# Retuned schedule of the sparse attention pipeline: row-scan lookahead, list deal and load points, the ScalarE/VectorE split of gathered slots, and the order of ScalarE's prepare step

A Trainium2 kernel in raw Bass, reviewed for correctness before it was run.

## The reference

~~~python
import numpy as np
import jax
import jax.numpy as jnp
def _softmax(x, axis=-1):
    return jax.nn.softmax(x, axis=axis)
def _gelu(x):
    return jax.nn.gelu(x, approximate=True)
def _silu(x):
    return jax.nn.silu(x)
def _sigmoid(x):
    return jax.nn.sigmoid(x)
def _layernorm(x, axis=-1, eps=1e-5):
    m = jnp.mean(x, axis=axis, keepdims=True)
    v = jnp.var(x, axis=axis, keepdims=True)
    return (x - m) / jnp.sqrt(v + eps)
def _scatter_add(tgt, idx, src, axis=0):
    return tgt.at[idx].add(src)
def _segment_sum(src, seg, n):
    return jax.ops.segment_sum(src, seg, n)
kernel_name = 'mk_adj_preln_d1_adj_256_b18c82'
def setup_inputs(seed: int = 0):
    np.random.seed(seed)
    _w = jnp.asarray
    def _rec_inputs():
        import jax
        import jax.numpy as jnp
        _gk = jax.random.key(seed)
        x = -0.000929 + 1 * jax.random.normal(jax.random.fold_in(_gk, 1), (8192, 256), jnp.float32)
        _w = (1.0 + jnp.arange(8192, dtype=jnp.float32)) ** -0.5
        _w = _w / _w.mean()
        _pij = jnp.clip(0.00195312 * _w[:, None] * _w[None, :], 0.0, 1.0)
        _a = jax.random.uniform(jax.random.fold_in(_gk, 2), (8192, 8192)) < _pij
        _a = jnp.logical_or(_a, jnp.eye(8192, dtype=bool))
        _af = _a.astype(jnp.float32)
        _af = _af * jax.random.uniform(jax.random.fold_in(_gk, 3), (8192, 8192), jnp.float32, 0.05, 1)
        adj = _af
        return x, adj
    x, adj = _rec_inputs()
    def _L0_gnn_setup():
        import jax, jax.numpy as jnp
        import numpy as np
        N = 4096
        IN = 256
        H = 8
        D = 32
        ALPHA = 0.2
        key = jax.random.key(seed)
        ks = jax.random.split(key, 9)
        xav = lambda k, sh: jax.random.normal(k, sh, jnp.float32) * np.float32(np.sqrt(2.0 / (sh[0] + sh[-1])))
        return {'x': jax.random.normal(ks[0], (N, IN), jnp.float32), 'adj_matrix': jax.random.uniform(ks[1], (N, N), jnp.float32), 'W': xav(ks[2], (H * D, IN)), 'We': xav(ks[3], (H, 1)), 'be': jnp.zeros((H,), jnp.float32), 'a_src': xav(ks[4], (H, D)), 'a_dst': xav(ks[5], (H, D)), 'Wr': xav(ks[6], (H * D, IN)), 'br': jnp.zeros((H * D,), jnp.float32)}
    _L0_gnn_all = _L0_gnn_setup()
    _L0_gnn_in = {k: v for k, v in _L0_gnn_all.items() if k in ('W', 'We', 'be', 'a_src', 'a_dst', 'Wr', 'br', )}
    del _L0_gnn_all
    return {
        "x": x,
        "adj": adj,
        "L0_gnn_W": _L0_gnn_in["W"],
        "L0_gnn_We": _L0_gnn_in["We"],
        "L0_gnn_be": _L0_gnn_in["be"],
        "L0_gnn_a_src": _L0_gnn_in["a_src"],
        "L0_gnn_a_dst": _L0_gnn_in["a_dst"],
        "L0_gnn_Wr": _L0_gnn_in["Wr"],
        "L0_gnn_br": _L0_gnn_in["br"],
    }
def reference(x, adj, L0_gnn_W, L0_gnn_We, L0_gnn_be, L0_gnn_a_src, L0_gnn_a_dst, L0_gnn_Wr, L0_gnn_br):
    import jax
    import jax.numpy as jnp
    def _L0_gnn_ref(x, adj_matrix, W, We, be, a_src, a_dst, Wr, br):
        import jax, jax.numpy as jnp
        import numpy as np
        N = 4096
        IN = 256
        H = 8
        D = 32
        ALPHA = 0.2
        n = x.shape[0]
        h = (x @ W.T).reshape(n, H, D)
        s_src = jnp.einsum('nhd,hd->nh', h, a_src)
        s_dst = jnp.einsum('nhd,hd->nh', h, a_dst)
        attn = s_src[:, None, :] + s_dst[None, :, :]
        attn = attn + adj_matrix[:, :, None] * We[:, 0] + be
        mask = (adj_matrix > 0)[:, :, None]
        attn = jnp.where(mask, attn, -jnp.inf)
        attn = jax.nn.leaky_relu(attn, ALPHA)
        attn = jax.nn.softmax(attn, axis=1)
        h_out = jnp.einsum('ijh,jhd->ihd', attn, h).reshape(n, H * D)
        return h_out + x @ Wr.T + br
    h = jnp.maximum(_layernorm(x, axis=-1), 0.0)
    x = x + _L0_gnn_ref(h, adj, L0_gnn_W, L0_gnn_We, L0_gnn_be, L0_gnn_a_src, L0_gnn_a_dst, L0_gnn_Wr, L0_gnn_br)
    return x
_drawn_inputs = setup_inputs
def setup_inputs(seed=0):
    import zlib
    import numpy as np
    out = dict(_drawn_inputs(seed))
    spreads = {'L0_gnn_be': (0.0, 2.0), 'L0_gnn_br': (0.0, 0.1)}
    factors = {'L0_gnn_We': 2.95, 'L0_gnn_a_src': 2.996}
    for name, (base, spread) in spreads.items():
        noise = np.random.default_rng([zlib.crc32(name.encode()), seed]).standard_normal(out[name].shape)
        drawn = base * np.exp(spread * noise) if base else spread * noise
        out[name] = jnp.asarray(drawn.astype(out[name].dtype))
    for name, factor in factors.items():
        out[name] = (out[name] * factor).astype(out[name].dtype)
    return out
~~~

## The kernel before

This version passed the check below.

Parts that the change does not touch are left out, as marked.

~~~python
from contextlib import ExitStack
import numpy as np
import concourse.bass as bass
from concourse import mybir
ALU = mybir.AluOpType
ACT = mybir.ActivationFunctionType
F32 = mybir.dt.float32
U32 = mybir.dt.uint32
I32 = mybir.dt.int32
AX_X = mybir.AxisListType.X
P = 128
N = 8192
IN = 256
H = 8
D = 32
HD = H * D
TILES = N // P
UNITS = TILES // 2
ROW = HD + H
ALPHA = 0.2
EPS = 1e-5
NEG = -1e30
PAD = 8
JBITS = 17
LOW = (1 << JBITS) - 1
GSLOTS = 86
LANES = 4
PIECES = 8
PIECE = N // PIECES
FIRST = 1
HEAD = 9
WINDOWS = (((0, 8, 16),), ((8, 24, 8),), ((24, 48, 4), (48, 64, 2)), ((64, 128, 2),))
WINDOW_AT = ((0, 6144), (1, 6144), (0, 0), (1, 0))
WINDOW_K = (60, 37, 29, 22)
WINDOW_SEGS = (
    (0, 8, 16, 24, 32, 41, 50, 60, 70, 80, 91, 105, 119, 134, 149, 167, 186, 205, 226, 249, 272, 299, 326, 355, 386, 418,
     453, 491, 530, 571, 615, 661, 711, 765, 823, 888, 965, 992),
    (0, 8, 17, 29, 43, 60, 79, 100, 123, 158, 195, 234, 275, 317, 362, 424, 486, 551, 619, 704, 791, 881, 989, 1100, 1230,
     1359, 1513, 1676, 1853, 1920),
    (0, 8, 20, 33, 51, 75, 101, 131, 164, 201, 241, 284, 331, 382, 436, 493, 572, 657, 747, 841, 938, 1039, 1141, 1246,
     1353, 1467, 1605, 1745, 1894, 2046, 2213, 2380, 2555, 2772, 2990, 3212, 3441, 3701, 3965, 4235, 4509, 4795, 5085,
     5379, 5681, 5987, 6144),
    (0, 10, 28, 53, 78, 111, 155, 206, 263, 327, 399, 475, 560, 652, 750, 852, 962, 1080, 1201, 1333, 1472, 1615, 1764,
     1920, 2149, 2390, 2632, 2886, 3147, 3410, 3683, 3958, 4246, 4534, 4829, 5132, 5445, 5765, 6085, 6144))
WINDOW_EXACT = (4, 1, 1, 0)
NV = len(WINDOWS)
PARTS = max(n for rows in WINDOWS for _, _, n in rows)
ML = 2 * H
GROUPS = ((1, (75, 48, 39)),
          (4, (50, 32, 28, 24)),
          (8, (36, 26, 24, 22, 20, 18, 17, 15)),
          (16, (29, 20, 18, 16, 15, 14, 13, 11)),
          (24, (25, 17, 15, 14, 13, 12, 11, 9)),
          (32, (22, 15, 14, 13, 12, 11, 10, 8)),
          (40, (23, 15, 13, 12, 10, 9, 8, 7)),
          (48, (23, 13, 12, 11, 10, 9, 8, 7)),
          (56, (20, 13, 11, 10, 9, 8, 7, 6)))
SEGS = {1: (35, 2.3), 2: (26, 2.0), 3: (19, 2.0), 4: (17, 1.9), 8: (14, 2.1), 14: (12, 1.8), 16: (9, 2.0), 24: (9, 2.1), 32: (7, 2.0),
        48: (7, 1.6)}
FOUND = (7, 9, 10, 11, 14, 16, 18, 20, 21, 22)
LEAD = 13
LISTS = (WINDOW_K,) + tuple(ks for _, ks in GROUPS)
GMAX = max(len(ks) for ks in LISTS)
KLIST = max(ks[0] for ks in LISTS)
KMAX = 8 * (KLIST // 8 + 1)
VMAX = 8 * max([n for n, _ in SEGS.values()] + [len(b) - 1 for b in WINDOW_SEGS])
WIDE = max(len(ks) * (HEAD + 2 * ks[0]) for ks in LISTS)
VALID = max(len(ks) * ks[0] for ks in LISTS)
RANKS = max(len(ks) * (ks[0] + 1) for ks in LISTS)
OUTS = 4
LATE = 3
GROUP = 8
HALF = N // 2
class Source:
    def __init__(self, c, t, group, place):
        self.c, self.t, self.K, self.group, self.place = c, t, group.K, group, place
        self.rounds = self.K // 8 + 1
        if t is None:
            self.bounds, self.exact = WINDOW_SEGS[place], WINDOW_EXACT[place]
            self.buf, self.col = WINDOW_AT[place]
        else:
            self.shape = SEGS[max(a for a in SEGS if a <= t)]
            self.bounds, self.exact = segments(*self.shape), 0
            self.buf, self.col = c % 2, 0
        self.segs = len(self.bounds) - 1
    def windows(self):
        p = 0
        for r0, r1, n in WINDOWS[self.place]:
            for w in range(n):
                yield p, r0, r1, N * w * w // (n * n), N * (w + 1) * (w + 1) // (n * n)
                p += r1 - r0
class Unit:
    def __init__(self, u, K, group, place):
        self.u, self.K, self.group, self.place = u, K, group, place
        self.partial = group.t0 is None
        self.act_slots = K // 2 if K < 18 else 10 if K < 20 or K > 38 else 14 if K < 32 else 16
        self.parts = 2 if K < 30 else 3 if K < 40 else 8
    def dve_parts(self):
        n = self.K - self.act_slots
        cuts = [n * i // self.parts for i in range(self.parts + 1)]
        return list(zip(cuts[:-1], cuts[1:]))
    def slots(self, lo, hi):
        at, n = (self.ring + lo) % GSLOTS, hi - lo
        first = min(n, GSLOTS - at)
        return [(lo, at, first)] + ([(lo + first, 0, n - first)] if n > first else [])
    def slot(self, k):
        return self.slots(k, k + 1)[0][1]
class Group:
    def __init__(self, g, t0, ks, first):
        self.g, self.t0, self.ks, self.n, self.K = g, t0, ks, len(ks), ks[0]
        self.W, self.D = HEAD + 2 * ks[0], ks[0] + 1
        self.first, self.listed = first, first + self.n
def plan():
    sources, units, groups = [], [], []
    for g, (t0, ks) in enumerate(((None, WINDOW_K),) + GROUPS):
        group = Group(g, t0, ks, len(units))
        groups.append(group)
        for i, K in enumerate(ks):
            sources.append(Source(len(sources), None if t0 is None else t0 + i, group, i))
            units.append(Unit(len(units), K, group, i))
    found = [FOUND[u] if u < len(FOUND) else min(len(sources), u + LEAD) for u in range(len(units))]
    for group in groups[1:]:
        group.ranked_at = min(u for u in range(len(units)) if found[u] >= group.listed)
        group.placed_at = group.ranked_at + 1
        group.dealt_after = min(max(group.placed_at + 1, group.first - 3), group.first - 1)
        group.loaded_after = min(group.dealt_after + 1, group.first - 1)
        assert group.placed_at < group.dealt_after <= group.loaded_after < group.first
    groups[0].deal_seq, groups[0].load_seq = 0, NV
    at, owner, part_sums, acts, issued = 0, [None] * GSLOTS, 0, 0, NV + 1
    for un in units:
        un.ring = at
        un.free_at = [owner[un.slot(k)] for k in range(un.K)]
        un.parts_before, un.act_before = part_sums, acts
        for n, (lo, hi) in enumerate(un.dve_parts()):
            for k in range(lo, hi):
                owner[un.slot(k)] = ("part_sum", part_sums + n + 1)
        for k in range(un.K - un.act_slots, un.K):
            owner[un.slot(k)] = ("tile_sum", un.u + 1)
        part_sums += un.parts
        acts += un.act_slots
        at = (at + un.K) % GSLOTS
        un.gather_seq = issued
        issued += un.K
        if un.u >= LATE:
            done = units[un.u - LATE]
            done.store_seq = issued
            issued += 2 if done.partial else 1
        for group in groups[1:]:
            if group.dealt_after == un.u:
                group.deal_seq = issued
                issued += group.n
            if group.loaded_after == un.u:
                group.load_seq = issued
                issued += 1
    for un in units[-LATE:]:
        un.store_seq = issued
        issued += 1
    return sources, units, groups, found, issued
def segments(n, power):
    bounds = [0]
    for s in range(1, n + 1):
        bounds.append(max(bounds[-1] + 8, int(round(N * (s / n) ** power))))
    return bounds
def gat_kernel(nc, x, adj, W, We, be, a_src, a_dst, Wr, br, out):
    table = nc.dram_tensor("table", (N + PAD, ROW), F32, kind="Internal").ap()
    resid = nc.dram_tensor("resid", (N, HD), F32, kind="Internal").ap()
    dst_rows = nc.dram_tensor("dst_rows", (H, N), F32, kind="Internal").ap()
    own_scores = nc.dram_tensor("own_scores", (P, H), F32, kind="Internal").ap()
    part_out = nc.dram_tensor("part_out", (NV * P, HD), F32, kind="Internal").ap()
    part_ml = nc.dram_tensor("part_ml", (NV * P, ML), F32, kind="Internal").ap()
    with ExitStack() as ctx:
        sources, units, groups, found, issued = plan()
        lists = [nc.dram_tensor(f"lists{group.g}", (group.n * P, group.W), F32, kind="Internal").ap() for group in groups]
        def sb(name, shape, dt=F32):
            return ctx.enter_context(nc.sbuf_tensor(name, shape, dt))
        def sem(name):
            return ctx.enter_context(nc.semaphore(name))
        banks = ctx.enter_context(nc.psum_tensor("banks", [P, 8, 512], F32))
# ... lines 179 to 203 left out
        stage, dealt = (arena[:, GSLOTS * ROW + i * 2 * WIDE:GSLOTS * ROW + (i + 1) * 2 * WIDE].rearrange(
            "p (b w) -> p b w", b=2) for i in range(2))
        work = sb("work", [P, max(5 * VMAX + 4 * KMAX, 2 * TILES * D)])
        val8, idx8, jpad, key_lo, key_hi = (work[:, i * VMAX:(i + 1) * VMAX] for i in range(5))
        idx8, jpad, key_lo, key_hi = (w.bitcast(U32) for w in (idx8, jpad, key_lo, key_hi))
# ... lines 209 to 215 left out
        def spare(width):
            left[0] += width
            assert left[0] <= 2 * TILES * D
            return work[:, left[0] - width:left[0]]
        numbers = spare(KLIST + 1)
        limits = spare(len(LISTS) * (KLIST + 1)).rearrange("p (g d) -> p g d", d=KLIST + 1)
        valid = spare(VALID)
        degree = sb("degree", [P, GMAX])
# ... lines 224 to 253 left out
        br_all = part(HD)
        window_base = [part(8 * so.segs) for so in sources[:NV]]
        window_u = part(NV).bitcast(U32)
        window_no, window_sq, row_no, steps3 = (part(n) for n in (NV, NV, 1, 8))
# ... lines 258 to 261 left out
        sdev = part(4 * 2).rearrange("p (u b) -> p u b", u=4)
        assert at[0] <= GSLOTS * ROW
        bias_m = gflat[:, 0:N]
        dst_bc = gflat[:, N:2 * N]
# ... lines 266 to 288 left out
        S = {n: sem(n) for n in (
# ... lines 290 to 330 left out
        def own_head(group):
            if group.t0 is None:
                return ids[:, 0:NV], window_scores[:, :, :], window_flags[:, :]
            rows = slice(group.t0, group.t0 + group.n)
            return ids[:, rows], s_all[:, rows, :], flags[:, rows]
        segs_before = [sum(so.segs for so in sources[:c]) for c in range(len(sources))]
        def scans_of(so, n):
            return sum(lo < (n + 1) * PIECE for lo in so.bounds[:-1])
        def loads_before(so):
            return sum(o.t is not None and o.buf == so.buf for o in sources[:so.c])
        last_find = min(u for u in range(len(units)) if found[u] == len(sources))
        comb_clear_at, comb_shift_at, comb_out_at, comb_store_at = (last_find + i for i in (0, 2, 3, 5))
        load_adj = lambda t: adj[bass.ts(t, P), :]
# ... lines 344 to 346 left out
        def _(sp):
# ... lines 348 to 366 left out
            for k in range(NV):
                so = sources[k]
                for p, r0, r1, c0, c1 in so.windows():
                    sp.dma_start(adj_sb[p:p + r1 - r0, so.buf, so.col:so.col + c1 - c0], adj[r0:r1, c0:c1]
# ... lines 371 to 376 left out
            for k in range(NV):
                for p, r0, r1, c0, c1 in sources[k].windows():
                    sp.dma_start(window_scores[p:p + r1 - r0, k, :], own_scores[r0:r1, :]).then_inc(S["own_in"], 16)
            for u in range(8, UNITS):
                load_x(u)
            for so in sources[NV:]:
                c, b = so.c, so.buf
                for n in range(PIECES):
                    cols = slice(n * PIECE, (n + 1) * PIECE)
                    lane = S[f"adj_in{b}{n % 2}"]
                    sp.wait_ge(S["scanned"], segs_before[c - 2] + scans_of(sources[c - 2], n))
                    if n >= 2:
                        sp.wait_ge(lane, 16 * (loads_before(so) * (PIECES // 2) + n // 2))
                    sp.dma_start(adj_sb[:, b, cols], load_adj(so.t)[:, cols]).then_inc(lane, 16)
            landed(sp, units[NV - 1].store_seq + 2)
            sp.wait_ge(S["comb_clear"], 2)
            base = 0
# ... lines 394 to 429 left out
        def _(pool):
# ... lines 431 to 438 left out
            for (n, power), base in seg_base.items():
                bounds = segments(n, power)
                for s in range(n):
                    last = pool.memset(base[:, 8 * s:8 * s + 8], float((bounds[s] + PAD) << JBITS))
            for so in sources[:NV]:
                for n in range(so.segs):
                    last = pool.memset(window_base[so.c][:, 8 * n:8 * n + 8], float((so.bounds[n] + PAD) << JBITS))
# ... lines 446 to 521 left out
            def load_dealt(group):
                landed(pool, group.deal_seq + group.n)
                if group.g >= 2:
                    before = groups[group.g - 2]
                    landed(pool, units[before.first + before.n - 1].store_seq + (2 if before.t0 is None else 1))
                    pool.wait_ge(S["pre_done"], before.first + before.n)
                lane = turn(group.load_seq)
                pool.dma_start(dealt[:, group.g % 2, 0:group.n * group.W].rearrange("p (n w) -> p n w", n=group.n),
# ... lines 530 to 550 left out
        def _(dve):
# ... lines 552 to 585 left out
            def normalize(u, q):
# ... lines 587 to 594 left out
                dve.wait_ge(S["mv_done"], u + 1)
                v.tensor_scalar(nmean[:, q, :], mv[:, q, :, 0], -1.0, None, ALU.mult).then_inc(S["nmean_done"], 1)
            def scales(u, q):
                dve.wait_ge(S["sd_done"], u + 1)
# ... lines 599 to 612 left out
            sorted_before = [2 * sum(so.rounds for so in sources[:c]) for c in range(len(sources))]
            def scan(c, first, end):
                so = sources[c]
                b, bounds = so.buf, so.bounds
# ... lines 617 to 621 left out
                for s in range(first, end):
                    if so.t is None:
                        dve.wait_ge(S[f"window_in{c}"], 16 * sum(1 for _ in so.windows()))
                    else:
                        pieces, before = -(-bounds[s + 1] // PIECE), loads_before(so)
                        for lane in range(2):
                            if pieces > lane:
                                dve.wait_ge(S[f"adj_in{b}{lane}"], 16 * (before * (PIECES // 2) + (pieces - lane + 1) // 2))
                    v.max(val8[:, 8 * s:8 * s + 8], a[:, bounds[s]:bounds[s + 1]]).then_inc(S["maxed"], 1)
                    if s:
                        index(s - 1)
                if end == so.segs:
                    index(so.segs - 1)
            def keys(c):
                so = sources[c]
                VN = 8 * so.segs
                base = window_base[c] if so.t is None else seg_base[so.shape][:, :]
                v.tensor_reduce(flag8[:, :], val8[:, 8 * so.exact:VN].rearrange("p (s e) -> p s e", e=8)[:, :, 7],
                                AX_X, ALU.max).then_inc(S["flag_a"], 1)
                dve.wait_ge(S["scanned"], segs_before[c] + so.segs)
                v.scalar_tensor_tensor(out=jpad[:, 0:VN], in0=idx8[:, 0:VN], scalar=float(1 << JBITS),
# ... lines 643 to 657 left out
            def sort_step(c, m):
# ... lines 659 to 664 left out
                if m % 2 == 0:
                    v.max(sl, kl)
                    v.max(sh, kh).then_inc(S["sorted_"], 1)
                elif q < so.rounds - 1:
                    v.match_replace(kl, sl, kl, 0.0)
# ... lines 670 to 673 left out
            def decode(c):
# ... lines 675 to 680 left out
                dve.wait_ge(S["sorted_"], sorted_before[c] + 2 * so.rounds)
                v.tensor_scalar(pv[:, :, 0], slot_lo[:, 0:K], JBITS, None, ALU.logical_shift_right)
                v.scalar_tensor_tensor(out=pv[:, :, 1], in0=slot_lo[:, 0:K], scalar=LOW, in1=ahi[:, 0:K],
                                       op0=ALU.bitwise_and, op1=ALU.bitwise_or).then_inc(S["decoded"], 1)
                dve.wait_ge(S["flag_a"], c + 1)
                flag = own_head(so.group)[2][:, so.place:so.place + 1]
                v.tensor_tensor(flag, flag8[:, :], slot_lo[:, K:K + 1].bitcast(F32), ALU.max
                                ).then_inc(S["flag_b"], 1)
            def count(group):
# ... lines 690 to 695 left out
                dv = numbers[:, 0:D].unsqueeze(1).to_broadcast([P, n, D])
                if group.t0 is None:
                    dve.wait_ge(S["own_in"], 16 * sum(1 for so in sources[:NV] for _ in so.windows()))
                v.tensor_copy(rec[:, :, 0].bitcast(U32), own_ids)
                v.tensor_copy(rec[:, :, 1:HEAD], own_s).then_inc(S["headed"], 1)
                dve.wait_ge(S["decoded"], group.listed)
                places = rec[:, :, HEAD:].bitcast(U32).rearrange("p n (k two) -> p n k two", two=2)[:, :, :, 0]
                v.tensor_scalar(va, places, 0.0, None, ALU.is_gt).then_inc(S["validated"], 1)
                dve.wait_ge(S["validated"], g + 1)
                v.tensor_reduce(degree[:, 0:n], va, AX_X, ALU.add).then_inc(S["counted"], 1)
# ... lines 706 to 711 left out
            def place(group):
# ... lines 713 to 720 left out
                dve.wait_ge(S["over_a"], g + 1)
                v.tensor_reduce(over[:, :], excess[:, 0:D], AX_X, ALU.max).then_inc(S["over_b"], 1)
                dve.wait_ge(S["rank_added"], g + 1)
                v.tensor_copy(rank[:, g % 2, 0:n], rank_f[:, 0:n]).then_inc(S["ranked"], 1)
                dve.wait_ge(S["over_b"], g + 1)
                dve.wait_ge(S["flag_b"], group.listed)
                v.tensor_tensor(own_flags, own_flags, over[:, 0:1].to_broadcast([P, n]), ALU.max
                                ).then_inc(S["over_c"], 1)
            def softmax_step(un, m):
# ... lines 730 to 732 left out
                zh, prh = (w.rearrange("p (k h) -> p h k", h=H) for w in (z, pr))
                row_max = ml[:, u, 0:H] if un.partial else rmax[:, :]
                row_sum = ml[:, u, H:ML] if un.partial else rsum[:, :]
                if m == 0:
                    landed(dve, un.gather_seq + K)
# ... lines 738 to 741 left out
                elif m == 1:
                    dve.wait_ge(S["z1"], u + 1)
                    v.scalar_tensor_tensor(out=z, in0=z, scalar=ALPHA, in1=z, op0=ALU.mult, op1=ALU.max
                                           ).then_inc(S["z2"], 1)
                elif m == 2:
                    dve.wait_ge(S["z2"], u + 1)
                    v.tensor_reduce(row_max, zh, AX_X, ALU.max).then_inc(S["z3"], 1)
                elif m == 3:
                    dve.wait_ge(S["z3"], u + 1)
# ... lines 751 to 766 left out
            def evacuate(un):
# ... lines 768 to 770 left out
                if u >= OUTS:
                    landed(dve, units[u - OUTS].store_seq + (2 if units[u - OUTS].partial else 1))
                v.tensor_tensor(out_sb[:, u % OUTS, :].rearrange("p (h d) -> p h d", d=D),
                                ps_sum[:, u % 2, :].rearrange("p (h d) -> p h d", d=D),
# ... lines 775 to 779 left out
            def combine_shift():
                dve.wait_ge(S["comb_in"], 16 * 2 * sum(len(rows) for rows in WINDOWS))
                v.tensor_reduce(comb_max, comb_ml[:, :, 0:H].rearrange("p w h -> p h w"), AX_X, ALU.max
                                ).then_inc(S["comb_maxed"], 1)
                dve.wait_ge(S["comb_maxed"], 1)
# ... lines 785 to 803 left out
            def windows_beside(u):
                if u == 1:
                    window_numbers()
                c, m = (u - 2) // 7, (u - 2) % 7
                if u < 2 or c >= NV:
                    return
                segs, steps = sources[c].segs, 2 * sources[c].rounds
                if m < 4:
                    scan(c, segs * m // 4, segs * (m + 1) // 4)
# ... lines 813 to 829 left out
            dve.wait_ge(S["over_c"], 1)
            v.tensor_reduce(flags[:, 0:1], window_flags[:, :], AX_X, ALU.max).then_inc(S["window_or"], 1)
            done_finds = NV
            for un in units:
                while done_finds < found[un.u] - 1:
                    find(done_finds)
                    for m in range(2 * sources[done_finds].rounds):
                        sort_step(done_finds, m)
                    decode(done_finds)
                    done_finds += 1
                c = done_finds if done_finds < found[un.u] else None
                steps = 0 if c is None else 2 * sources[c].rounds
                if c is not None:
                    find(c)
                for m in range(max(steps, 7)):
                    if m < steps:
                        sort_step(c, m)
                    softmax_step(un, m)
                weight(un)
                if c is not None:
                    decode(c)
                    done_finds += 1
                if un.u:
                    evacuate(units[un.u - 1])
                for group in groups[1:]:
                    if group.placed_at == un.u:
                        place(group)
                    if group.ranked_at == un.u:
# ... lines 858 to 862 left out
                if un.u == comb_out_at:
                    combine_out()
            evacuate(units[-1])
            dve.wait_ge(S["fl_t"], 1)
            v.tensor_reduce(flagT[:, :], ps_flag[0:TILES, 0:P], AX_X, ALU.max).then_inc(S["fl_max"], 1)
            dve.wait_ge(S["fl_row"], 1)
            v.tensor_scalar(flag_row[:, :], ps_flag_row[0:1, 0:TILES], 0.0, None, ALU.is_gt).then_inc(S["fl_ready"], 1)
            dve.wait_ge(S["fl_ready"], 1)
            v.tensor_reduce(group_row[:, :], flag_row[:, :].rearrange("p (g r) -> p g r", r=GROUP), AX_X, ALU.max
                            ).then_inc(S["gr_ready"], 1)
            done = dve.alloc_register("dense_dve")
            dve.reg_mov(done, 0)
            dve.wait_ge(S["gr_ready"], 1)
            def dense_tile(dve, t):
# ... lines 877 to 880 left out
                    def scores(g, h, b):
                        u = [u_sb[b][:, r * HALF:(r + 1) * HALF] for r in range(2)]
                        def leak(r):
                            v.scalar_tensor_tensor(out=u[r], in0=u[r], scalar=ALPHA, in1=u[r],
                                                   op0=ALU.mult, op1=ALU.max).then_inc(S["d_leak"], 1)
                        hold(dve, S["d_pv"], g + 1)
                        v.tensor_scalar(u[0], a_t[:, 0:HALF], we_all[:, bass.ds(h, 1)],
# ... lines 888 to 893 left out
                        for r in range(2):
                            hold(dve, S["d_src"] if r else S["d_own"], g + 1)
                            hold(dve, S["d_w"], g * 2 + (r + 1))
                            v.tensor_tensor_reduce(u[r], u[r], dst_bc[:, r * HALF:(r + 1) * HALF], 1.0, -3e38,
                                                   ALU.add, ALU.max, umax[:, r:r + 1]).then_inc(S["d_u1"], 1)
                        dve.wait_ge(S["d_u1"], g * 2 + 3)
                        leak(0)
                        dve.wait_ge(S["d_u1"], g * 2 + 4)
                        v.tensor_tensor(ushift[:, b:b + 1], umax[:, 0:1], umax[:, 1:2], ALU.max).then_inc(S["d_m1"], 1)
                        dve.wait_ge(S["d_m1"], g + 1)
                        v.scalar_tensor_tensor(out=uleak[:, b:b + 1], in0=ushift[:, b:b + 1], scalar=ALPHA,
                                               in1=ushift[:, b:b + 1], op0=ALU.mult, op1=ALU.max
                                               ).then_inc(S["d_m2"], 1)
                        dve.wait_ge(S["d_m2"], g + 1)
                        v.tensor_scalar(nmax[:, b:b + 1], uleak[:, b:b + 1], -1.0, None, ALU.mult
                                        ).then_inc(S["d_m"], 1)
                        leak(1)
# ... lines 911 to 922 left out
                    G = n * H
# ... lines 924 to 936 left out
        def _(act):
            s = nc.scalar
            act.wait_ge(S["eps_set"], 1)
            def centre(u, q):
                act.wait_ge(S["nmean_done"], u + 1)
                if not isinstance(u, int) or u >= 2:
                    act.wait_ge(S["hnT_ps"], u - 1)
                for b in range(2):
# ... lines 945 to 951 left out
            def copies(u, q):
                act.wait_ge(S["proj_done"], u + 1)
                if not isinstance(u, int) or u >= 2:
                    half = u // 2 if isinstance(u, int) else u >> 1
                    act.wait_ge(S[f"hd_out{q % 2}"], half * 16)
                    act.wait_ge(S["s_done"], u - 1)
                act.wait_ge(S["rstd_done"], u + 1)
                for b in range(2):
                    last = s.activation(hd_sb[:, q % 2, b, :], ps_hd[:, q % 2, b, :], ACT.Copy,
                                        scale=rstd[:, q, b:b + 1])
                last.then_inc(S["hd_copied"], 1)
            for u in range(UNITS):
                centre(u, u % 4)
                deviation(u, u % 4)
                if u:
                    turned(u - 1, (u - 1) % 4)
                if u >= 2:
                    copies(u - 2, (u - 2) % 4)
            turned(UNITS - 1, 3)
            copies(UNITS - 2, 2)
            copies(UNITS - 1, 3)
            def prepare(un):
                K, b = un.K, un.u % 2
                rec = record(un)
                listed(act, un)
                if un.u >= 2:
                    act.wait_ge(S["exped"], un.u - 1)
                pv = pre[:, b, 0:K * H].rearrange("p (k h) -> p h k", h=H)
                for h in range(H):
                    last = s.activation(pv[:, h, :], pairs(rec, K)[:, :, 1], ACT.Identity,
                                        scale=we_all[:, h:h + 1], bias=rec[:, 1 + h:2 + h])
                last.then_inc(S["pre_done"], 1)
            def exps(un):
                u, K, b = un.u, un.K, un.u % 2
                act.wait_ge(S["z_ready"], u + 1)
                if u >= 2:
                    act.wait_ge(S["act_weighted"], units[u - 1].act_before)
                s.activation(prob[:, b, 0:K * H], pre[:, b, 0:K * H], ACT.Exp).then_inc(S["exped"], 1)
                act.wait_ge(S["exped"], u + 1)
                for k in range(K - un.act_slots, K):
                    for h in range(H):
                        g = gath[:, un.slot(k), h * D:(h + 1) * D]
                        last = s.activation(g, g, ACT.Copy, scale=prob[:, b, k * H + h:k * H + h + 1])
                    last.then_inc(S["act_weighted"], 1)
            prepare(units[0])
            for un in units:
                if un.u + 1 < len(units):
                    prepare(units[un.u + 1])
                exps(un)
                if un.u == comb_shift_at:
                    act.wait_ge(S["comb_shift"], 1)
                    s.activation(comb_w, comb_w, ACT.Exp).then_inc(S["comb_exp"], 1)
            done = act.alloc_register("dense_act")
            act.reg_mov(done, 0)
            act.wait_ge(S["gr_ready"], 1)
            def dense_tile(act, t):
                    n = act.snap(done)
                    def edge_scores(g, h, b):
                        hold(act, S["d_pv"], g + 1)
                        half = slice(HALF, N)
                        s.activation(u_sb[b][:, half], a_t[:, half], ACT.Identity, scale=we_all[:, bass.ds(h, 1)],
                                     bias=s_all[:, bass.ds(t, 1), bass.ds(h, 1)].rearrange("p a h -> p (a h)")
                                     ).then_inc(S["d_src"], 1)
                    def exponentials(g, b, r):
                        act.wait_ge(S["d_leak"], g * 2 + (r + 1))
                        act.wait_ge(S["d_m"], g + 1)
                        u = u_sb[b][:, r * HALF:(r + 1) * HALF]
                        s.activation(u, u, ACT.Exp, bias=nmax[:, b:b + 1], accum_out=uden2[:, b, r:r + 1]
                                     ).then_inc(S["d_exp"], 1)
                    def sums_out(g, b):
                        act.wait_ge(S["d_acc"], g + 1)
                        s.activation(ot_sb[:, b, :], ps_acc[:, b, :], ACT.Copy).then_inc(S["d_ot"], 1)
                    def head(g, h, b, first=False, last=False):
                        exponentials(g, b, 0)
                        if not first:
                            sums_out(g - 1, 1 - b)
                        for q in range(16):
                            if q == 2 and not last:
                                edge_scores(g + 1, h + 1, 1 - b)
                            if q == 6:
                                exponentials(g, b, 1)
                            act.wait_ge(S["d_tr"], g * 16 + (q + 1))
                            act.wait_ge(S["d_used"], g * 16 + (q + 1))
                            s.activation(pt_sb[q % 4], ps_pt[q % 4], ACT.Copy).then_inc(S["d_ev"], 1)
                    G = n * H
                    act.wait_ge(S["d_adj"], n * 16 + 16)
                    edge_scores(G, 0, 0)
                    head(G, 0, 0, first=True)
                    with act.Fori(0, H // 2 - 1) as hp:
                        for h in (1, 2):
                            head(G + hp * 2 + h, hp * 2 + h, h % 2)
                    head(G + 7, 7, 1, last=True)
                    sums_out(G + 7, 1)
                    act.wait_ge(S["d_fin"], n * H + H)
                    act.dma_start(out[bass.ts(t, P), :], dout[:, :]).then_inc(S["d_out"], 16)
# ... lines 1047 to 1051 left out
        def _(pe):
# ... lines 1053 to 1074 left out
            def maps(u, q):
                pe.wait_ge(S["hnT_done"], u + 1)
                if not isinstance(u, int) or u >= 2:
                    pe.wait_ge(S["hd_copied"], u - 1)
                    pe.wait_ge(S["res_done"], u - 1)
# ... lines 1080 to 1097 left out
            def tile_sums(un):
# ... lines 1099 to 1101 left out
                for n, (lo, hi) in enumerate(un.dve_parts()):
# ... lines 1103 to 1106 left out
                    last.then_inc(S["part_sum"], 1)
                for n in range(un.act_slots):
                    k = K - un.act_slots + n
                    pe.wait_ge(S["act_weighted"], un.act_before + n + 1)
                    last = m.matmul(ps_sum[:, u % 2, :], ident[:, :], gath[:, un.slot(k), 0:HD],
                                    start=False, stop=(k == K - 1))
                last.then_inc(S["tile_sum"], 1)
            def ranks(group):
# ... lines 1115 to 1121 left out
                for i in range(n):
                    m.matmul(rv[:, i, :], ones[:, :], above_sum[:, 0:D], start=False, stop=False)
                    for j in range(i):
                        m.matmul(rv[:, i, :], ones[:, :], same[:, j * D:(j + 1) * D], start=False,
                                 stop=(i == n - 1 and j == i - 1))
                m.matmul(ps_above[:, 0:D], ones[:, :], above_sum[:, 0:D], start=True, stop=True
                         ).then_inc(S["rank_ps"], 1)
            pe.wait_ge(S["hd_copied"], UNITS)
            ranks(groups[0])
            for un in units:
                tile_sums(un)
                for group in groups[1:]:
                    if group.ranked_at == un.u:
                        ranks(group)
            pe.wait_ge(S["over_c"], len(groups))
            pe.wait_ge(S["flag_b"], len(sources))
            pe.wait_ge(S["window_or"], 1)
            m.transpose(ps_flag[0:TILES, 0:P], flags[:, :], ident[:, :]).then_inc(S["fl_t"], 1)
# ... lines 1140 to 1147 left out
            def dense_tile(pe, t):
                    n = pe.snap(done)
                    def turn_back(g, b):
                        hold(pe, S["d_ot"], g + 1)
                        m.transpose(ps_out[:, b, :], ot_sb[:, b, :], ident[0:D, 0:D]).then_inc(S["d_oT"], 1)
                    def head(h, b, landed, first=False):
                        g = n * H + h
                        pe.wait_ge(S[f"d_h{b}"], n * (16 * H // 2) + landed)
                        hv = h_sb[b][:, :].rearrange("p (c d) -> p c d", d=D)
                        def weighted(q):
                            pe.wait_ge(S["d_ev"], g * 16 + (q + 1))
                            for r in range(4):
                                last = m.matmul(ps_acc[:, b, :], hv[:, 4 * q + r, :],
                                                pt_sb[q % 4][:, r * P:(r + 1) * P], start=(q == 0 and r == 0),
                                                stop=(q == 15 and r == 3))
                            return last.then_inc(S["d_used"], 1)
                        for q in range(16):
# ... lines 1165 to 1169 left out
                            last.then_inc(S["d_tr"], 1)
                            if q == 1 and not first:
                                turn_back(g - 1, 1 - b)
                            if q >= 2:
# ... lines 1174 to 1178 left out
                        pe.sem_inc(S["d_acc"], 1)
                    head(0, 0, 16, first=True)
                    with pe.Fori(0, H // 2 - 1) as hp:
                        head(hp * 2 + 1, 1, hp * 16 + 16)
# ... lines 1183 to 1187 left out
_INS = ["x", "adj", "L0_gnn_W", "L0_gnn_We", "L0_gnn_be", "L0_gnn_a_src", "L0_gnn_a_dst", "L0_gnn_Wr", "L0_gnn_br"]
_OUTS = [((N, HD), "float32")]
def kernel(**inputs):
# ... lines 1191 to 1196 left out
    for name in _INS:
        a = _np.ascontiguousarray(inputs[name])
        arrays[f"in_{name}_dram"] = a
        args.append(nc.dram_tensor(f"in_{name}_dram", a.shape, _mybir.dt.from_np(a.dtype), kind="ExternalInput").ap())
    for i, (shape, dtype) in enumerate(_OUTS):
        dt = _mybir.dt.from_np(_np.dtype(dtype))
        args.append(nc.dram_tensor(f"out_{i}_dram", shape, dt, kind="ExternalOutput").ap())
    gat_kernel(nc, *args)
    r = _run(nc, [arrays], core_ids=[0])
    got = tuple(r.results[0][f"out_{i}_dram"] for i in range(len(_OUTS)))
    return got[0]
~~~

## The change

The change replaces the rule-based lookahead with an explicit table of how many rows are scanned by each unit, and with per-group distances for dealing and loading the sorted neighbour lists. ScalarE takes a uniform two fifths of each unit's gathered slots. At a group border ScalarE prepares the next unit only after the current unit's exponentials, so a late list load does not hold up the current unit. The aim is better overlap of scan, gather and softmax with unchanged arithmetic.

~~~diff
--- before.py
+++ after.py
@@ -56,10 +56,13 @@
           (48, (23, 13, 12, 11, 10, 9, 8, 7)),
           (56, (20, 13, 11, 10, 9, 8, 7, 6)))
 SEGS = {1: (35, 2.3), 2: (26, 2.0), 3: (19, 2.0), 4: (17, 1.9), 8: (14, 2.1), 14: (12, 1.8), 16: (9, 2.0), 24: (9, 2.1), 32: (7, 2.0),
         48: (7, 1.6)}
-FOUND = (7, 9, 10, 11, 14, 16, 18, 20, 21, 22)
-LEAD = 13
+FOUND = (8, 11, 12, 14, 16, 18, 21, 24, 26, 28, 30, 31, 32, 33, 34, 35, 37, 38, 38, 39,
+         40, 41, 42, 43, 45, 46, 46, 47, 48, 49, 50, 50, 51, 53, 53, 54, 55, 56, 57, 58,
+         58, 59, 60, 61, 62, 63, 63, 63, 64, 65, 65, 66, 67)
+DEAL_AHEAD = (0, 1, 3, 2, 3, 5, 3, 8, 7, 3)
+LOAD_AHEAD = (0, 1, 2, 1, 2, 4, 2, 4, 2, 2)
 LISTS = (WINDOW_K,) + tuple(ks for _, ks in GROUPS)
 GMAX = max(len(ks) for ks in LISTS)
 KLIST = max(ks[0] for ks in LISTS)
 KMAX = 8 * (KLIST // 8 + 1)
@@ -92,9 +95,9 @@
 class Unit:
     def __init__(self, u, K, group, place):
         self.u, self.K, self.group, self.place = u, K, group, place
         self.partial = group.t0 is None
-        self.act_slots = K // 2 if K < 18 else 10 if K < 20 or K > 38 else 14 if K < 32 else 16
+        self.act_slots = 2 * K // 5
         self.parts = 2 if K < 30 else 3 if K < 40 else 8
     def dve_parts(self):
         n = self.K - self.act_slots
         cuts = [n * i // self.parts for i in range(self.parts + 1)]
@@ -117,15 +120,15 @@
         groups.append(group)
         for i, K in enumerate(ks):
             sources.append(Source(len(sources), None if t0 is None else t0 + i, group, i))
             units.append(Unit(len(units), K, group, i))
-    found = [FOUND[u] if u < len(FOUND) else min(len(sources), u + LEAD) for u in range(len(units))]
+    found = [FOUND[u] if u < len(FOUND) else len(sources) for u in range(len(units))]
     for group in groups[1:]:
         group.ranked_at = min(u for u in range(len(units)) if found[u] >= group.listed)
         group.placed_at = group.ranked_at + 1
-        group.dealt_after = min(max(group.placed_at + 1, group.first - 3), group.first - 1)
-        group.loaded_after = min(group.dealt_after + 1, group.first - 1)
-        assert group.placed_at < group.dealt_after <= group.loaded_after < group.first
+        group.dealt_after = min(max(group.placed_at, group.first - DEAL_AHEAD[group.g]), group.first - 1)
+        group.loaded_after = min(max(group.dealt_after, group.first - LOAD_AHEAD[group.g]), group.first - 1)
+        assert group.placed_at <= group.dealt_after <= group.loaded_after < group.first
     groups[0].deal_seq, groups[0].load_seq = 0, NV
     at, owner, part_sums, acts, issued = 0, [None] * GSLOTS, 0, 0, NV + 1
     for un in units:
         un.ring = at
@@ -994,11 +997,14 @@
                         last = s.activation(g, g, ACT.Copy, scale=prob[:, b, k * H + h:k * H + h + 1])
                     last.then_inc(S["act_weighted"], 1)
             prepare(units[0])
             for un in units:
-                if un.u + 1 < len(units):
-                    prepare(units[un.u + 1])
+                following = units[un.u + 1] if un.u + 1 < len(units) else None
+                if following and following.group is un.group:
+                    prepare(following)
                 exps(un)
+                if following and following.group is not un.group:
+                    prepare(following)
                 if un.u == comb_shift_at:
                     act.wait_ge(S["comb_shift"], 1)
                     s.activation(comb_w, comb_w, ACT.Exp).then_inc(S["comb_exp"], 1)
             done = act.alloc_register("dense_act")
~~~

## The check

The check is the build for the chip, then a run in the instruction-level simulator with its race detector on. The run must end, and the outputs must be finite and agree with the reference within bounds. The ways it can end:

A. it passes
B. a data race: two accesses to the same memory (SBUF, PSUM or DRAM) that nothing orders, a PSUM bank conflict among them
C. a semaphore race: a wait that different increments can meet, or an increment or clear that is not ordered with a wait and can change what the wait sees
D. deadlock or hang: instructions wait on each other for ever, whether the build finds the cycle, the simulator stops, or the run times out
E. NaN or inf turns up in an output or on the way
F. wrong values: finite, but they differ from the reference by more than the check allows
G. a read of memory that was never written or still holds another tile's data, or an access out of bounds
H. the build refuses the kernel: no space, an operand or instruction that the hardware rules do not allow, or a check of the builder such as low-precision accumulation
I. the chip stops the program with an error

## The review, before the run

**Plan geometry.** Groups 0 to 9 start at units 0, 4, 7, 11, 19, 27, 35, 43, 51 and 59. There are 67 units and 67 sources. `FOUND` has 53 entries, never decreases, and ends at 67.

| g | ranked | placed | dealt_after | loaded_after | first |
|---|---|---|---|---|---|
| 1 | 0 | 1 | 3 | 3 | 4 |
| 2 | 1 | 2 | 4 | 5 | 7 |
| 3 | 6 | 7 | 9 | 10 | 11 |
| 4 | 9 | 10 | 16 | 17 | 19 |
| 5 | 15 | 16 | 22 | 23 | 27 |
| 6 | 23 | 24 | 32 | 33 | 35 |
| 7 | 32 | 33 | 35 | 39 | 43 |
| 8 | 41 | 42 | 44 | 49 | 51 |
| 9 | 52 | 53 | 56 | 57 | 59 |

The assert `placed_at <= dealt_after <= loaded_after < first` holds for every row, so the build's own check lets the plan through.

**The `dealt` buffer, two halves by `group.g % 2`.** The load of group g overwrites the list of group g-2. `load_dealt` guards this with `landed(pool, units[before.first + before.n - 1].store_seq + ...)`. The stores are issued in the same numbered sequence as the loads, and the store of unit v comes at step v + `LATE` = v + 3. The load must therefore not precede step (last unit of g-2) + 3, and no assert states this.

- g3: store of unit 6 at step 9, load at 10. Safe.
- g4 to g9: stores at 13, 21, 29, 37, 45 and 53; loads at 17, 23, 33, 39, 49 and 57. Safe.
- g2: the last unit of group 0 is unit 3, stored at step 6. The load is now at step 5.

The sequence numbers for g2 start from `issued` = 5.

- Gathers of units 0 to 3 (60, 37, 29, 22) bring it to 153. Unit 0's store takes 153–154, g1's deals 155–157 and its load 158.
- Unit 4 gathers 159–233, unit 1's store takes 234–235, and g2's deals take 236–239.
- Unit 5 gathers 240–287, unit 2's store takes 288–289, and g2's load is number 290.
- Unit 6 gathers 291–329, and unit 3's store is 330–331.

Before issuing number 290, the pool waits until the first 332 transfers have landed. Numbers 291 to 331 come later in that same queue, so the wait cannot be met.

The old plan had g2 ranked at 3, placed at 4, dealt at 5 and loaded at 6. Step 6 issues unit 3's store before the loads, so it just worked. `LOAD_AHEAD[2] = 2` moves the load one step too early.

**What stops with it.** VectorE's softmax for unit 6 waits on `landed(dve, un.gather_seq + K)`, which is 330. ScalarE's `exps` for unit 6 waits for `z_ready` 7, and PE follows. Nothing outside the pool queue can issue the missing transfers. The pool loop itself is not shown, but the plan fixes its order and `turn(group.load_seq)` follows that numbering.

**ScalarE order.** Delaying `prepare(following)` across a group border is sound. `pre_done` still rises in unit order, and `exped >= un.u - 1` still protects the two halves of `pre`.

**Slot split.** `2 * K // 5` gives 2 (K = 6) to 30 (K = 75) slots. VectorE keeps at least 4, and at least 29 where there are 8 parts, so no part is empty. `owner`, `act_before`, `dve_parts` and PE's loops all derive from the same value. The largest unit, 75 slots, fits the ring of 86.

**Earlier scans.** Source 11 is decoded at unit 2 and shares a list parity with g1, which is dealt at step 3. That deal needs weight(1), evacuate(0) and place at unit 1, all earlier on VectorE. The later groups checked have the same slack.

**Numerics and memory.** Formulas, shapes and buffer sizes are unchanged. Only the split between ScalarE and VectorE moves.

The place that deserves the least trust is `loaded_after` for group 2 against the `store_seq` wait in `load_dealt`.

A 4%, B 1%, C 1%, D 91%, E 0.5%, F 1%, G 0.5%, H 0.5%, I 0.5%.

Forecast: D

## The result

The version deadlocked.

~~~text
DeadlockException: Deadlock detected!
simulate(): machine quiescent with 40 timeline(s) still parked — deadlock:
  core 0 I-12242: parked on SemWait { wait: SyncWait { sync_type: semaphore, id: 186, ant_name: Some("landed0"), wait_mode: sem_ge_imm, wait_value: Some(1328), wait_reg: None }, receive_overhead_ns: 11 }
  core 0 I-18940: parked on SemWait { wait: SyncWait { sync_type: semaphore, id: 193, ant_name: Some("z_ready"), wait_mode: sem_ge_imm, wait_value: Some(7), wait_reg: None }, receive_overhead_ns: 4 }
  core 0 I-24076: parked on DeviceAcquire { device: Engine { engine: PE, component: WAIT_STAGE }, role: OTHER, parts: DeviceParts { mask: 65535, mode: 0 } }
  core 0 I-24076: parked on SemWait { wait: SyncWait { sync_type: semaphore, id: 197, ant_name: Some("weighted"), wait_mode: sem_ge_imm, wait_value: Some(32), wait_reg: None }, receive_overhead_ns: 29 }
  core 0 I-24077: parked on DeviceAcquire { device: Engine { engine: PE, component: WAIT_STAGE }, role: OTHER, parts: DeviceParts { mask: 65535, mode: 0 } }
  core 0 I-24078: parked on DeviceAcquire { device: Engine { engine: PE, component: WAIT_STAGE }, role: OTHER, parts: DeviceParts { mask: 65535, mode: 0 } }
  core 0 I-24079: parked on DeviceAcquire { device: Engine { engine: PE, component: WAIT_STAGE }, role: OTHER, parts: DeviceParts { mask: 65535, mode: 0 } }
  core 0 I-24080: parked on DeviceAcquire { device: Engine { engine: PE, component: WAIT_STAGE }, role: OTHER, parts: DeviceParts { mask: 65535, mode: 0 } }
  core 0 I-24081: parked on DeviceAcquire { device: Engine { engine: PE, component: WAIT_STAGE }, role: OTHER, parts: DeviceParts { mask: 65535, mode: 0 } }
  core 0 I-24082: parked on DeviceAcquire { device: Engine { engine: PE, component: WAIT_STAGE }, role: OTHER, parts: DeviceParts { mask: 65535, mode: 0 } }
  core 0 I-24083: parked on DeviceAcquire { device: Engine { engine: PE, component: WAIT_STAGE }, role: OTHER, parts: DeviceParts { mask: 65535, mode: 0 } }
  core 0 I-24085: parked on DeviceAcquire { device: Engine { engine: PE, component: ISSUE_QUEUE }, role: OTHER, parts: DeviceParts { mask: 65535, mode: 0 } }
  core 0 I-3435: parked on SemWait { wait: SyncWait { sync_type: semaphore, id: 186, ant_name: Some("landed0"), wait_mode: sem_ge_imm, wait_value: Some(1328), wait_reg: None }, receive_overhead_ns: 8 }
  core 0 I-621: parked on SemWait { wait: SyncWait { sync_type: semaphore, id: 164, ant_name: Some("scanned"), wait_mode: sem_ge_imm, wait_value: Some(429), wait_reg: None }, receive_overhead_ns: 0 }
  Core 0: PL waits for an instruction of its own.
[cut]
~~~

## The repair

A later version passed the same check. Against the failing version:

~~~diff
--- before.py
+++ after.py
@@ -55,19 +55,19 @@
           (40, (23, 15, 13, 12, 10, 9, 8, 7)),
           (48, (23, 13, 12, 11, 10, 9, 8, 7)),
           (56, (20, 13, 11, 10, 9, 8, 7, 6)))
 SEGS = {1: (35, 2.3), 2: (26, 2.0), 3: (19, 2.0), 4: (17, 1.9), 8: (14, 2.1), 14: (12, 1.8), 16: (9, 2.0), 24: (9, 2.1), 32: (7, 2.0),
         48: (7, 1.6)}
 FOUND = (8, 11, 12, 14, 16, 18, 21, 24, 26, 28, 30, 31, 32, 33, 34, 35, 37, 38, 38, 39,
          40, 41, 42, 43, 45, 46, 46, 47, 48, 49, 50, 50, 51, 53, 53, 54, 55, 56, 57, 58,
          58, 59, 60, 61, 62, 63, 63, 63, 64, 65, 65, 66, 67)
 DEAL_AHEAD = (0, 1, 3, 2, 3, 5, 3, 8, 7, 3)
-LOAD_AHEAD = (0, 1, 2, 1, 2, 4, 2, 4, 2, 2)
+LOAD_AHEAD = (0, 1, 1, 1, 2, 4, 2, 4, 2, 2)
 LISTS = (WINDOW_K,) + tuple(ks for _, ks in GROUPS)
 GMAX = max(len(ks) for ks in LISTS)
 KLIST = max(ks[0] for ks in LISTS)
 KMAX = 8 * (KLIST // 8 + 1)
 VMAX = 8 * max([n for n, _ in SEGS.values()] + [len(b) - 1 for b in WINDOW_SEGS])
 WIDE = max(len(ks) * (HEAD + 2 * ks[0]) for ks in LISTS)
 VALID = max(len(ks) * ks[0] for ks in LISTS)
 RANKS = max(len(ks) * (ks[0] + 1) for ks in LISTS)
 OUTS = 4
~~~

## Why

**The fault.** The new plan loads group 2's list one step before the store which that load must wait for. Both sit in one numbered sequence, with the load first.

Group 2 starts at unit 7. `FOUND` reaches its last source (`listed` = 11) at unit 1, so `placed_at` is 2. With `DEAL_AHEAD[2] = 3` and `LOAD_AHEAD[2] = 2`, `dealt_after` is max(2, 4) = 4 and `loaded_after` is max(4, 5) = 5.

`load_dealt` reuses the half that group 0 used. It first runs `landed(pool, units[before.first + before.n - 1].store_seq + (2 if before.t0 is None else 1))`, where that unit is unit 3. By `if un.u >= LATE`, unit 3's store belongs to step 6.

The count in `plan()` starts at `NV + 1` = 5:

- gathers of units 0 to 3: up to 153; unit 0's store and group 1's deals and load: up to 159;
- step 4: 75 gathers, unit 1's store and four deals: up to 240;
- step 5: 48 gathers and unit 2's store: up to 290, then group 2's load is number 290;
- step 6: unit 6's gathers are 291 to 329, and unit 3's store is 330 and 331.

The load at 290 therefore waits for 332 landed transfers, of which 291 to 331 stand behind it. With `LANES = 4` this is 83 per lane, and 83 × 16 = 1328, the printed `landed0` value. The tool adds "PL waits for an instruction of its own".

**The other waiters follow from it.**

- VectorE at unit 6 waits for `un.gather_seq + K` = 330. Spread over four lanes this is also 83 on lane 0, which accounts for the second 1328.
- ScalarE waits for `z_ready` 7, the value `u + 1` of `exps` for unit 6.
- `weighted` 32 fits PE at the first part of unit 6: earlier units have 8 + 3 + 2 + 2 + 8 + 8 = 31 parts.
- `scanned` 429 fits SP. By unit 6 VectorE has scanned sources 0 to 20, which is 425 segments. Loading the first piece of source 23 needs four segments of source 21, which VectorE scans only at unit 7.

**Why the earlier plan ran.** Its `FOUND` ranked group 2 at unit 3, so it was placed at 4, dealt at 5 and loaded at 6, behind unit 3's store. No assert in `plan()` demanded that order. By arithmetic the old rule with the new `FOUND` would also give load step 5 (not run). The assert relates ranking, dealing, loading and first use, but not the store that frees the buffer.

**The repair.** `LOAD_AHEAD[2]` goes from 2 to 1, so `loaded_after` is 6. Unit 6's gathers are now 290 to 328, unit 3's store is 329 and 330, and the load is 331. It waits for 331 transfers, all ahead of it. The guard in `load_dealt` is untouched, so this cures the order and does not silence a check. It is the only line changed. The new `FOUND`, `DEAL_AHEAD`, `act_slots` and ScalarE `prepare` order all stay, and that version passed.

An assert that `loaded_after` is at least the last unit of group g-2 plus `LATE` would catch this in `plan()` (not run). It presumes, as the count does, that the store comes first within a step.

**Not settled.** The message does not name the engine of each parked instruction. The pool loop, `turn` and the body of `landed` are left out. Assigning waits to engines and lanes rests on the matching values.

## On a chip

A chip would hang as well: the pool's stream waits on a semaphore that only later entries of the same stream can raise. This rests on the code's numbering and on the Trainium skill's page on debugging hangs, which names an unsatisfiable set of semaphore waits as a cause of kernel hangs; no chip run is shown.

## The review in hindsight

The review was right in letter and cause. The deciding step was to take the wait in `load_dealt` as a condition on the plan: "The load must therefore not precede step (last unit of g-2) + 3, and no assert states this." It then tested groups 2 to 9, to which the wait applies, found only group 2 failing (load at 5, store at 6), and counted the transfers to 332 against a load at number 290. The printed `landed0` value 1328 is that 332 divided over four lanes and multiplied by 16.

Its prediction for the other engines also held. VectorE's target of 330 gives the same lane value, and `z_ready` 7 appears as stated. It did not work out SP's wait, which is only a follower. The hidden pool loop was named as a limit. No real flaw is visible.

## What to carry to other kernels

When a schedule table decides where a buffer's refill is issued, check each refill against the issue position of the transfer that frees the buffer, not only against the buffer's producer and first use. If one in-order stream issues both, the freeing transfer must have the smaller number, or a refill that waits for it is never issued. Speeding up an early stage can remove a delay that kept this order by chance, so state the order as an assert in the planner.
